# A change to a kernel

A Trainium2 kernel in raw Bass. Each change is traced through the code before it is run; then its result is given, and at the end why.

## The kernel

This version passes the check below. Parts that the changes do not touch are left out, as marked.

~~~python
from contextlib import ExitStack
import concourse.bass as bass
from concourse import mybir
F32 = mybir.dt.float32
F32R = mybir.dt.float32r
BF16 = mybir.dt.bfloat16
I32 = mybir.dt.int32
U32 = mybir.dt.uint32
ALU = mybir.AluOpType
ACT = mybir.ActivationFunctionType
AX_X = mybir.AxisListType.X
EPS = 1e-5
ROUND = 12582912.0
NOWHERE = 1048576.0
LOWEST = -3.0e38
def gnn_moe(nc, x, src, dst, gnn_w, gnn_b, gate_w, re_w1, re_b1, re_w2, re_b2, se_w1, se_b1, se_w2, se_b2, out):
    N, D = x.shape
    NE = src.shape[0]
    E, _, F = re_w1.shape
    SH = se_w1.shape[0]
    TOP = 4
    KC = D // 128
    J = 4
    P = 125
    T = N // P
    G = T // J
    GN = P * J
    NB = NE // P
    K = 5
    NS = NB // K
    SB = K * P
    MC = E * F // 128
    SF = SH * F
    SH0 = 128 - SF
    LN = 13
    XS = 4
# ... lines 37 to 42 left out
    with ctx:
        def sb(name, shape, dt=F32, scope=ctx):
            return scope.enter_context(nc.sbuf_tensor(name, shape, dt))
        def sem(name):
            return ctx.enter_context(nc.semaphore(name))
        ps = ctx.enter_context(nc.psum_tensor("ps", [128, 8, 512], F32))
        in_place = ExitStack()
        low_rows = [sb(f"low_rows{i}", [128, J, D], F32R, in_place) for i in range(XS)]
        in_place.close()
        x_tile = [sb(f"x_tile{i}", [128, J, D]) for i in range(XS)]
        b1 = sb("b1", [128, MC + 1])
        ident = sb("ident", [128, 128])
        expert_of = sb("expert_of", [128, MC, 128], F32R)
        neg_half = sb("neg_half", [128, NB])
        half, inv_128, eps4, zero4 = sb("half", [128, J]), sb("inv_128", [128, J]), sb("eps4", [128, J]), sb("zero4", [128, J])
        dis, dis2x2 = sb("dis", [128, T]), sb("dis2x2", [128, T])
        s_node = sb("s_node", [128, T])
        table_row = sb("table_row", [128, T], U32)
        gb, w_sum, beta = sb("gb", [128, KC]), sb("w_sum", [128, KC]), sb("beta", [128, KC])
        early = ExitStack()
        at_src = sb("at_src", [128, NE], F32, early)
        a_src = sb("a_src", [128, NB, P], BF16, early)
        b_src = sb("b_src", [128, NB, T], BF16, early)
        a_dst16 = sb("a_dst16", [128, NB, P], BF16, early)
        picked = sb("picked", [128, NB, T], F32, early)
# ... lines 68 to 73 left out
        quot = sb("quot", [128, 2, NB], F32, early)
        quot_r = sb("quot_r", [128, 2, NB], F32, early)
        rest = sb("rest", [128, 2, NB], F32, early)
        deg = sb("deg", [128, T], F32, early)
# ... lines 78 to 85 stand in the diff
        not_before = sb("not_before", [128, SB], F32, early)
        node_f = sb("node_f", [128, 2, NB], F32, early)
        node_u = sb("node_u", [128, 2, NB], U32, early)
        deg_src = sb("deg_src", [128, NB], F32, early)
        dis_src = sb("dis_src", [128, NB], F32, early)
        degree = sb("degree", [128, T], F32, early)
        dis2 = sb("dis2", [128, T], F32, early)
# ... lines 93 to 95 left out
        kept = sb("kept", [128, NS, T], F32, early)
        newest = sb("newest", [128, NS, T], F32, early)
        no_edge = sb("no_edge", [128, T], F32, early)
        prior_f = sb("prior_f", [128, 2, NB], F32, early)
        prior_row = sb("prior_row", [128, NB], U32, early)
        with ExitStack() as in_place:
            low_more = sb("low_more", [128, NB - XS * J, D], F32R, in_place)
        x_more = sb("x_more", [128, NB - XS * J, D], F32, early)
        e_hi = sb("e_hi", [128, 2, K, D], F32R, early)
        same = sb("same", [128, 2, (K * (K + 1) // 2) * P], F32R, early)
        sums = sb("sums", [128, 2, K, D], F32, early)
# ... lines 107 to 132 stand in the diff
        st2, sc2 = sb("st2", [128, J, 6]), sb("sc2", [128, LN, J])
        lg = sb("lg", [128, J, E + TOP])
        top8 = sb("top8", [128, J, 8])
        left = sb("left", [128, J, E + TOP])
# ... lines 137 to 142 stand in the diff
        deg_counted, deg_ready, deg_looked, deg_src_ready = (
            sem("deg_counted"), sem("deg_ready"), sem("deg_looked"), sem("deg_src_ready"))
        same_ready, last_ready, last_spread, newest_ready = (
            sem("same_ready"), sem("last_ready"), sem("last_spread"), sem("newest_ready"))
# ... lines 147 to 153 stand in the diff
        e_stats_ready, e_mv_ready, e_scalars, e_normed = sem("e_stats_ready"), sem("e_mv_ready"), sem("e_scalars"), sem("e_normed")
        e_split_hi, e_split_lo, e_summed = sem("e_split_hi"), sem("e_split_lo"), sem("e_summed")
        prior_clear, prior_in, sum_ready, table_in = sem("prior_clear"), sem("prior_in"), sem("sum_ready"), sem("table_in")
        x_loaded = [sem(f"x_loaded{i}") for i in range(XS)]
        stored = [sem(f"stored{i}") for i in range(XS)]
        u_zeroed, u_in, idx_copied = sem("u_zeroed"), sem("u_in"), sem("idx_copied")
        st1_done, ln1_done = sem("st1_done"), sem("ln1_done")
        z_scaled, z_ready, z_turned = sem("z_scaled"), sem("z_ready"), sem("z_turned")
        zT_hi_ok, zT_lo_ok = sem("zT_hi_ok"), sem("zT_lo_ok")
        gnn_done, x1_done = sem("gnn_done"), sem("x1_done")
        st2_done, ln2_done = sem("st2_done"), sem("ln2_done")
        xn_ready, xn_turned = sem("xn_ready"), sem("xn_turned")
        xT_hi_ok, xT_lo_ok = sem("xT_hi_ok"), sem("xT_lo_ok")
        ffn1_done, act_done = sem("ffn1_done"), sem("act_done")
        lg_turned, gated, tanh_done = sem("lg_turned"), sem("gated"), sem("tanh_done")
        comb_turned, h_hi_ok, h_lo_ok = sem("comb_turned"), sem("h_hi_ok"), sem("h_lo_ok")
        spread, weighed = sem("spread"), sem("weighed")
        ffn2_done, out_ready = sem("ffn2_done"), sem("out_ready")
# ... lines 172 to 177 left out
        W_BANK = [6, 7, 6, 7]
# ... lines 179 to 182 left out
        def f32(ap):
            return ap.bitcast(F32)
# ... lines 185 to 195 left out
        def edge_rows(b):
            return x_tile[b // J][0:P, b % J, :] if b < XS * J else x_more[0:P, b - XS * J, :]
# ... lines 198 to 204 left out
        block = ctx.enter_context(nc.Block())
        @block.sync
        def _(sp):
            sp.dma_start(idx_rows[:, 0, :], src.rearrange("(b q) -> b q", q=P)).then_inc(idx_in, 16)
# ... lines 209 to 219 stand in the diff
                             re_w1[:, rows, :].rearrange("e p f -> p e f")).then_inc(w1_in, 16)
                sp.dma_start(w1_n[:, c, MC, SH0:128].rearrange("p (j f) -> p j f", f=F),
                             se_w1[:, rows, :].rearrange("j p f -> p j f")).then_inc(w1_in, 16)
            def write_sums(s):
                for b0, b1_ in ((0, 3), (3, K)):
                    sp.wait_ge(sum_ready, K * s + b1_)
                    rows_v = table[(K * s + b0) * P:(K * s + b1_) * P, :].rearrange("(i q) d -> q i d", q=P)
                    for rows in (slice(0, HALF), slice(HALF, P)):
                        sp.dma_start(rows_v[rows, :, :], sums[rows, s % 2, b0:b1_, :]).then_inc(table_in, 16)
            def load(k, u):
                g, slot, rnd = steps(k, u)
                after(sp, stored[slot], 32 * rnd)
                for rows in (slice(0, HALF), slice(HALF, P)):
                    sp.dma_start(x_tile[slot][rows, :, :].rearrange("p j d -> p (j d)"),
                                 x_v[rows, bass.ds(g * J * D, J * D)]).then_inc(x_loaded[slot], 16)
            def store(k, u):
                g, slot, rnd = steps(k, u)
                sp.wait_ge(out_ready, J * (g + 1))
                for rows in (slice(0, HALF), slice(HALF, P)):
                    sp.dma_start(out_v[rows, bass.ds(g * J * D, J * D)],
                                 x_tile[slot][rows, :, :].rearrange("p j d -> p (j d)")).then_inc(stored[slot], 16)
            def first():
                for s in range(NS):
# ... lines 243 to 250 stand in the diff
                        sp.dma_start(w2_n[0:E, MC, :], re_b2).then_inc(w2_in, 16)
                        sp.dma_start(w2_n[E:E + SH, MC, :], se_b2).then_inc(w2_in, 16)
                        sp.dma_start(w2_n[SH0:128, MC, :], se_w2.rearrange("j f d -> (j f) d")).then_inc(w2_in, 16)
            def body(k, u):
# ... lines 255 to 257 left out
            with sp.Fori(0, (G - XS) // XS) as k:
# ... lines 259 to 262 left out
            for slot in range(XS):
                sp.wait_ge(stored[slot], 32 * len(range(slot, G, XS)))
        @block.gpsimd
        def _(pool):
            gp = nc.gpsimd
            gp.memset(ident[:, :], 0.0).then_inc(consts, 1)
            gp.memset(expert_f[:, :, :], 0.0).then_inc(consts, 1)
            gp.memset(not_before[:, :], 1.0).then_inc(consts, 1)
            gp.memset(neg_half[:, :], -0.5).then_inc(consts, 1)
            gp.iota(row_iota[:, :], [[1, 128]], base=0, channel_multiplier=0).then_inc(consts, 1)
            gp.iota(edge_row[:, :], [[P, NB]], base=1, channel_multiplier=1).then_inc(consts, 1)
            gp.memset(half[:, :], 0.5).then_inc(consts, 1)
            gp.memset(inv_128[:, :], 4.0 / D).then_inc(consts, 1)
            gp.memset(eps4[:, :], 4.0 * EPS).then_inc(consts, 1)
            gp.memset(zero4[:, :], 0.0).then_inc(consts, 1)
# ... lines 278 to 287 left out
            gp.tensor_copy(expert_of[:, :, :], expert_f[:, :, :]).then_inc(consts, 1)
# ... lines 289 to 292 left out
            def edge_scalars(s):
# ... lines 294 to 296 left out
                gp.tensor_scalar(e_sc[0:P, 0, cols], e_mv[0:P, cols, 1], EPS, None, ALU.add).then_inc(e_scalars, 1)
                pool.wait_ge(e_scalars, at + 1)
                pool.wait_ge(deg_src_ready, 2 * (s + 1))
                gp.tensor_tensor(e_sc[0:P, 1, cols], e_sc[0:P, 0, cols], deg_src[0:P, cols], ALU.mult).then_inc(e_scalars, 1)
                pool.wait_ge(e_scalars, at + 2)
                gp.tensor_tensor(e_sc[0:P, 2, cols], e_sc[0:P, 1, cols], neg_half[0:P, cols], ALU.pow).then_inc(e_scalars, 1)
                pool.wait_ge(e_scalars, at + 3)
                gp.tensor_tensor(e_sc[0:P, 3, cols], e_sc[0:P, 2, cols], e_mv[0:P, cols, 0], ALU.mult).then_inc(e_scalars, 1)
                pool.wait_ge(e_scalars, at + 4)
                gp.tensor_scalar(e_sc[0:P, 4, cols], e_sc[0:P, 3, cols], -1.0, None, ALU.mult).then_inc(e_scalars, 1)
            def clear_prior(s):
                if s >= 2:
                    pool.wait_ge(table_in, 64 * (s - 1))
                gp.memset(sums[0:P, s % 2, :, :], 0.0).then_inc(prior_clear, 1)
            def gather_prior(s):
                pool.wait_ge(prior_clear, s)
                pool.wait_ge(prior_rows, 4 * s)
                pool.wait_ge(table_in, 64 * s)
                for i in range(K):
                    gp.indirect_dma_start(sums[0:P, s % 2, i, :], None, table[0:s * SB, :],
                                          bass.IndirectOffsetOnAxis(prior_row[0:P, K * s + i:K * s + i + 1], 0),
                                          bounds_check=s * SB - 1, oob_is_err=False).then_inc(prior_in, 16)
            def dis_quarter(n):
                cols = slice(n * NB, (n + 1) * NB)
                gp.tensor_tensor(dis[0:P, cols], degree[0:P, cols], neg_half[0:P, :], ALU.pow).then_inc(dis_ready, 1)
            pool.wait_ge(node_ready, 3)
            for b in range(3 * K):
                gather_edges(b)
            edge_scalars(0)
            for b in range(3 * K, NB):
# ... lines 327 to 343 stand in the diff
                tt(t[0:P, 1, :], stats[0:P, :, 1], stats[0:P, :, 4], ALU.subtract).then_inc(done, 1)
                tt(t[0:P, 2, :], stats[0:P, :, 2], stats[0:P, :, 5], ALU.add).then_inc(done, 1)
                pool.wait_ge(done, at + 3)
                tt(t[0:P, 3, :], t[0:P, 1, :], t[0:P, 1, :], ALU.mult).then_inc(done, 1)
                tt(t[0:P, 4, :], t[0:P, 2, :], inv_128[0:P, :], ALU.mult).then_inc(done, 1)
                tt(t[0:P, 5, :], t[0:P, 0, :], half[0:P, :], ALU.mult).then_inc(done, 1)
# ... lines 350 to 354 left out
                tt(t[0:P, 8, :], t[0:P, 7, :], neg_half[0:P, 0:J], ALU.pow).then_inc(done, 1)
            def ln1(k, u):
# ... lines 357 to 360 left out
                pool.wait_ge(st1_done, J * (g + 1))
                half_rstd(st1, sc1, ln1_done, at)
                pool.wait_ge(ln1_done, at + 9)
                gp.tensor_tensor(sc1[0:P, 9, :], sc1[0:P, 8, :], dis2x2[0:P, cols], ALU.mult).then_inc(ln1_done, 1)
                pool.wait_ge(ln1_done, at + 10)
                gp.tensor_tensor(sc1[0:P, 10, :], sc1[0:P, 9, :], sc1[0:P, 5, :], ALU.mult).then_inc(ln1_done, 1)
                pool.wait_ge(ln1_done, at + 11)
                pool.wait_ge(idx_copied, g + 1)
# ... lines 369 to 380 stand in the diff
                                          bounds_check=table_end, oob_is_err=False).then_inc(u_in, 16)
            def ln2(k, u):
                g, _, _ = steps(k, u)
# ... lines 384 to 388 left out
                gp.tensor_tensor(sc2[0:P, 9, :], sc2[0:P, 8, :], sc2[0:P, 8, :], ALU.add).then_inc(ln2_done, 1)
                pool.wait_ge(ln2_done, at + 10)
                gp.tensor_tensor(sc2[0:P, 10, :], sc2[0:P, 9, :], sc2[0:P, 5, :], ALU.mult).then_inc(ln2_done, 1)
# ... lines 392 to 401 stand in the diff
                fetch(k, u + 2)
                ln2(k, u + 1)
            def last(k, u):
# ... lines 405 to 408 left out
        def _(act):
            sc = nc.scalar
            def turn_evacuate(n, bank):
                act.wait_ge(at_turned, n + 1)
# ... lines 413 to 423 stand in the diff
                    act.wait_ge(e_normed, b + 1)
                    sc.activation(e_hi[0:P, s % 2, b - K * s, :], edge_rows(b), ACT.Copy).then_inc(e_split_hi, 1)
            for n in range(5):
                turn_evacuate(n, 3 + n)
            act.wait_ge(hot_ready, 3)
# ... lines 429 to 450 stand in the diff
                g, slot, _ = steps(k, u)
                act.wait_ge(ln1_done, LN * (g + 1))
                for j in range(J):
                    after(act, z_turned, J * (g - 1) + j + 1)
                    sc.activation(z_tile[0:P, j, :], x_tile[slot][0:P, j, :], ACT.Identity,
                                  bias=sc1[0:P, 11, j:j + 1], scale=sc1[0:P, 9, j:j + 1]).then_inc(z_scaled, 1)
            def scale2(k, u):
                g, slot, _ = steps(k, u)
                act.wait_ge(ln2_done, (LN - 1) * (g + 1))
                for j in range(J):
                    after(act, xn_turned, J * (g - 1) + j + 1)
                    sc.activation(xn_tile[0:P, j, :], x_tile[slot][0:P, j, :], ACT.Identity,
                                  bias=sc2[0:P, 11, j:j + 1], scale=sc2[0:P, 9, j:j + 1]).then_inc(xn_ready, 1)
            def z_hi(k, u, j):
                g, _, _ = steps(k, u)
                act.wait_ge(z_turned, J * g + j + 1)
                sc.activation(zT_hi[:, j, :, :].rearrange("p c q -> p (c q)"), ps[:, TR[j % 2], 0:KC * P],
                              ACT.Copy).then_inc(zT_hi_ok, 1)
            def xn_hi(k, u, j):
                g, _, _ = steps(k, u)
                act.wait_ge(xn_turned, J * g + j + 1)
                sc.activation(xT_hi[:, :, j, :], ps[:, TR[j % 2], 0:KC * P].rearrange("p (c q) -> p c q", q=P),
                              ACT.Copy).then_inc(xT_hi_ok, 1)
            def gelu(k, u, m):
# ... lines 475 to 477 left out
                sc.activation(hid[:, m, :], ps[:, BANK[1 + m], 0:GN], ACT.Gelu, bias=b1[:, m:m + 1]).then_inc(act_done, 1)
            def h_high(k, u, m):
                g, _, _ = steps(k, u)
                act.wait_ge(weighed, J * g + m + 1)
                sc.activation(h_hi[:, m, :], hid[:, m, :], ACT.Copy).then_inc(h_hi_ok, 1)
# ... lines 483 to 496 left out
            def body(k, u, more=2):
# ... lines 498 to 500 left out
                sc.activation(logits_f[0:E, :], ps[0:E, BANK[0], 0:GN], ACT.Copy).then_inc(act_done, 1)
                after(act, h_lo_ok, 6 * (g - 1) + 1)
                sc.activation(hid[SH0:128, MC, :], ps[SH0:128, BANK[0], 0:GN], ACT.Gelu,
                              bias=b1[SH0:128, MC:MC + 1]).then_inc(act_done, 1)
                act.wait_ge(act_done, 6 * g + 2)
                sc.activation(h_hi[SH0:128, MC, :], hid[SH0:128, MC, :], ACT.Copy).then_inc(h_hi_ok, 1)
# ... lines 507 to 533 left out
        def _(dve):
# ... lines 535 to 567 left out
            def edge_same(s):
                if s >= 2:
                    dve.wait_ge(e_summed, K * (s - 1))
                for i in range(K):
                    b, first, w = K * s + i, same_cols(i, i).start, (K - i) * P
                    v.scalar_tensor_tensor(out=same[0:P, s % 2, first:first + w], in0=dst_bc[0:P, b * P:b * P + w],
                                           scalar=node_f[0:P, 1, b:b + 1], in1=not_before[0:P, 0:w], op0=ALU.is_equal,
                                           op1=ALU.mult, accum_out=matches[0:P, b:b + 1]).then_inc(same_ready, 1)
            def edge_last(s):
                cols = slice(K * s, K * (s + 1))
                dve.wait_ge(same_ready, K * (s + 1))
                v.scalar_tensor_tensor(out=last_row[0:P, cols], in0=matches[0:P, cols], scalar=1.0, in1=edge_row[0:P, cols],
                                       op0=ALU.is_equal, op1=ALU.mult).then_inc(last_ready, 1)
                dve.wait_ge(last_ready, 2 * s + 1)
                v.tensor_tensor(b_last[0:P, cols, :], b_dst[0:P, cols, :], spread_over(last_row, s), ALU.mult).then_inc(last_ready, 1)
            def edge_newest(s):
                here = ps[0:P, 5, s * T:(s + 1) * T]
                dve.wait_ge(last_spread, s + 1)
                if s == 0:
                    v.tensor_copy(newest[0:P, 0, :], here).then_inc(newest_ready, 1)
                    return
                dve.wait_ge(newest_ready, 2 * s - 1)
                v.scalar_tensor_tensor(out=kept[0:P, s, :], in0=here, scalar=0.0, in1=newest[0:P, s - 1, :],
                                       op0=ALU.is_equal, op1=ALU.mult).then_inc(newest_ready, 1)
                dve.wait_ge(newest_ready, 2 * s)
                v.tensor_tensor(newest[0:P, s, :], here, kept[0:P, s, :], ALU.add).then_inc(newest_ready, 1)
            def prior_pick(s):
                cols = slice(K * s, K * (s + 1))
                at = 4 * (s - 1)
                dve.wait_ge(prior_looked, s)
                v.tensor_tensor(b_prior[0:P, cols, :], ps[0:P, 6 + (s - 1) % 2, 0:K * T].rearrange("p (b t) -> p b t", t=T),
                                b_dst[0:P, cols, :], ALU.mult).then_inc(prior_rows, 1)
                dve.wait_ge(prior_rows, at + 1)
                v.tensor_reduce(prior_f[0:P, 0, cols], b_prior[0:P, cols, :], AX_X, ALU.add).then_inc(prior_rows, 1)
                dve.wait_ge(prior_rows, at + 2)
                v.tensor_scalar(prior_f[0:P, 1, cols], prior_f[0:P, 0, cols], 0.0, NOWHERE, ALU.is_equal, ALU.mult).then_inc(prior_rows, 1)
                dve.wait_ge(prior_rows, at + 3)
                v.scalar_tensor_tensor(out=prior_row[0:P, cols], in0=prior_f[0:P, 0, cols], scalar=-1.0,
                                       in1=prior_f[0:P, 1, cols], op0=ALU.add, op1=ALU.add).then_inc(prior_rows, 1)
            def deg_pick(s):
                cols = slice(K * s, K * (s + 1))
                dve.wait_ge(deg_looked, s + 1)
                v.tensor_tensor(picked[0:P, cols, :], ps[0:P, s, 0:K * T].rearrange("p (b t) -> p b t", t=T),
                                b_src[0:P, cols, :], ALU.mult).then_inc(deg_src_ready, 1)
                dve.wait_ge(deg_src_ready, 2 * s + 1)
                v.tensor_reduce(deg_src[0:P, cols], picked[0:P, cols, :], AX_X, ALU.add).then_inc(deg_src_ready, 1)
            def edge_stats(s):
                dve.wait_ge(xe_in[s], 16 * K)
                for b in range(K * s, K * (s + 1)):
                    v.bn_stats(e_stats[0:P, b, :], edge_rows(b)).then_inc(e_stats_ready, 1)
# ... lines 618 to 620 left out
            def edge_lo(s):
                for b in range(K * s, K * (s + 1)):
                    dve.wait_ge(e_split_hi, b + 1)
                    v.tensor_tensor(low_edge_rows(b), edge_rows(b), f32(e_hi[0:P, s % 2, b - K * s, :]),
                                    ALU.subtract).then_inc(e_split_lo, 1)
            def edge_add(s):
                dve.wait_ge(prior_in, 16 * K * s)
                for i in range(K):
                    dve.wait_ge(e_summed, K * s + i + 1)
                    v.tensor_tensor(sums[0:P, s % 2, i, :], ps[0:P, i, :], sums[0:P, s % 2, i, :], ALU.add).then_inc(sum_ready, 1)
            dve.wait_ge(bc_in, 16)
            dve.wait_ge(consts, 12)
            edge_same(0)
            edge_last(0)
# ... lines 635 to 641 stand in the diff
            dve.wait_ge(deg_src_ready, 2 * NS)
            dve.wait_ge(consts, 14)
# ... lines 644 to 651 stand in the diff
            edge_newest(1)
# ... lines 653 to 693 stand in the diff
            v.tensor_tensor(dis2x2[0:P, :], dis2[0:P, :], dis2[0:P, :], ALU.add).then_inc(s_ready, 1)
# ... lines 695 to 712 stand in the diff
                after(dve, ln1_done, LN * g)
                for j in range(J):
                    v.bn_stats(st1[0:P, j, :], x_tile[slot][0:P, j, :]).then_inc(st1_done, 1)
            def add_edges(k, u):
                g, _, _ = steps(k, u)
                dve.wait_ge(u_in, 64 * (g + 1))
                for j in range(J):
                    dve.wait_ge(z_scaled, J * g + j + 1)
                    v.scalar_tensor_tensor(out=z_tile[0:P, j, :], in0=u_tile[0:P, j, :], scalar=sc1[0:P, 12, j:j + 1],
                                           in1=z_tile[0:P, j, :], op0=ALU.mult, op1=ALU.add).then_inc(z_ready, 1)
            def z_low(k, u, j):
                g, _, _ = steps(k, u)
                dve.wait_ge(zT_hi_ok, J * g + j + 1)
                hi = zT_hi[:, j, :, :].rearrange("p c q -> p (c q)")
                v.tensor_tensor(zT_lo[:, j, :, :].rearrange("p c q -> p (c q)"), ps[:, TR[j % 2], 0:KC * P], f32(hi),
                                ALU.subtract).then_inc(zT_lo_ok, 1)
            def xn_low(k, u, j):
                g, _, _ = steps(k, u)
                dve.wait_ge(xT_hi_ok, J * g + j + 1)
                v.tensor_tensor(xT_lo[:, :, j, :], ps[:, TR[j % 2], 0:KC * P].rearrange("p (c q) -> p c q", q=P),
                                f32(xT_hi[:, :, j, :]), ALU.subtract).then_inc(xT_lo_ok, 1)
            def residual1(k, u, j):
                g, slot, _ = steps(k, u)
                x_j = x_tile[slot][0:P, j, :]
# ... lines 737 to 742 left out
                v.bn_stats(st2[0:P, j, :], x_j).then_inc(st2_done, 1)
# ... lines 744 to 748 left out
            def weigh(k, u, m):
# ... lines 750 to 752 left out
                v.tensor_tensor(hid[:, m, :], ps[:, SPREAD[m % 2], 0:GN], hid[:, m, :], ALU.mult).then_inc(weighed, 1)
            def h_low(k, u, m):
                g, _, _ = steps(k, u)
                dve.wait_ge(h_hi_ok, 6 * g + 3 + m)
                v.tensor_tensor(h_lo[:, m, :], hid[:, m, :], f32(h_hi[:, m, :]), ALU.subtract).then_inc(h_lo_ok, 1)
            def wide(col):
                return col.unsqueeze(2).to_broadcast((P, J, E))
            def gate_probs(k, u):
# ... lines 761 to 764 left out
                v.tensor_copy(lg[0:P, :, 0:E], ps[0:P, SMALL, :].rearrange("p (j e) -> p j e", e=128)[:, :, 0:E]).then_inc(gated, 1)
                dve.wait_ge(gated, at + 1)
                v.tensor_reduce(gs[0:P, 4, :], lg[0:P, :, 0:E], AX_X, ALU.max).then_inc(gated, 1)
                for j in range(J):
                    v.max(top8[0:P, j, :], lg[0:P, j, 0:E]).then_inc(gated, 1)
                dve.wait_ge(gated, at + 6)
                v.tensor_tensor(gt[0:P, 0], lg[0:P, :, 0:E], wide(gs[0:P, 4, :]), ALU.subtract).then_inc(gated, 1)
                v.memset(top8[0:P, :, TOP:8], LOWEST).then_inc(gated, 1)
            def gate_combine(k, u):
# ... lines 774 to 776 left out
                v.tensor_scalar(gt[0:P, 2], gt[0:P, 1], -1.0, 1.0, ALU.mult, ALU.add).then_inc(gated, 1)
# ... lines 778 to 780 left out
                v.scalar_tensor_tensor(out=gt[0:P, 4], in0=gt[0:P, 1], scalar=1.0, in1=gt[0:P, 3],
                                       op0=ALU.add, op1=ALU.mult).then_inc(gated, 1)
# ... lines 783 to 787 left out
                v.scalar_tensor_tensor(out=gt[0:P, 5], in0=gt[0:P, 4], scalar=-1.0, in1=wide(gs[0:P, 1, :]),
                                       op0=ALU.add, op1=ALU.mult).then_inc(gated, 1)
                for j in range(J):
                    v.match_replace(left[0:P, j, :], top8[0:P, j, :], lg[0:P, j, :], -LOWEST).then_inc(gated, 1)
                dve.wait_ge(tanh_done, 2 * g + 2)
                v.tensor_scalar(gt[0:P, 7], gt[0:P, 6], -1.0, 1.0, ALU.mult, ALU.add).then_inc(gated, 1)
# ... lines 794 to 796 left out
                v.scalar_tensor_tensor(out=gt[0:P, 9], in0=gt[0:P, 6], scalar=1.0, in1=gt[0:P, 8],
                                       op0=ALU.add, op1=ALU.mult).then_inc(gated, 1)
                dve.wait_ge(gated, at + 21)
                v.scalar_tensor_tensor(out=gt[0:P, 10], in0=left[0:P, :, 0:E], scalar=-LOWEST, in1=gt[0:P, 9],
                                       op0=ALU.is_equal, op1=ALU.mult).then_inc(gated, 1)
                dve.wait_ge(gated, at + 22)
                v.tensor_reduce(gs[0:P, 2, :], gt[0:P, 10], AX_X, ALU.add).then_inc(gated, 1)
                dve.wait_ge(gated, at + 23)
                v.reciprocal(gs[0:P, 3, :], gs[0:P, 2, :]).then_inc(gated, 1)
# ... lines 806 to 812 stand in the diff
                stats1(0, 1)
                for j in range(J):
                    residual1(0, 0, j)
# ... lines 816 to 820 left out
            def body(k, u, more=2):
                g, _, _ = steps(k, u)
                if more == 2:
                    stats1(k, u + 2)
                gate_probs(k, u)
                dve.wait_ge(h_hi_ok, 6 * g + 1)
                v.tensor_tensor(h_lo[SH0:128, MC, :], hid[SH0:128, MC, :], f32(h_hi[SH0:128, MC, :]),
                                ALU.subtract).then_inc(h_lo_ok, 1)
# ... lines 829 to 834 left out
                v.tensor_tensor(h_lo[0:E + SH, MC, :], ps[0:E + SH, SMALL, 0:GN], f32(h_hi[0:E + SH, MC, :]),
                                ALU.subtract).then_inc(h_lo_ok, 1)
# ... lines 837 to 870 left out
        def _(pe):
# ... lines 872 to 903 left out
            def spread_last(s):
                if s == 0:
                    pe.wait_ge(at_ready, 9)
                    pe.wait_ge(a_dst_ready, 1)
                pe.wait_ge(last_ready, 2 * s + 2)
                for i in range(K):
                    b = K * s + i
                    op = t.matmul(ps[0:P, 5, s * T:(s + 1) * T], a_dst[0:P, b, :], b_last[0:P, b, :], start=i == 0, stop=i == K - 1)
                op.then_inc(last_spread, 1)
            def look_prior(s):
                pe.wait_ge(newest_ready, 2 * s - 1)
                if s == 1:
                    pe.wait_ge(at_ready, 10)
                if s == 3:
                    pe.wait_ge(prior_rows, 1)
                for i in range(K):
                    b = K * s + i
                    op = t.matmul(ps[0:P, 6 + (s - 1) % 2, i * T:(i + 1) * T], at_dst[0:P, b * P:(b + 1) * P],
                                  newest[0:P, s - 1, :], start=True, stop=True)
                op.then_inc(prior_looked, 1)
            def sum_edges(s):
                for i in range(K):
                    pe.wait_ge(same_ready, K * s + i + 1)
                    pe.wait_ge(e_split_lo, K * s + i + 1)
                    if s:
                        pe.wait_ge(sum_ready, K * (s - 1) + i + 1)
                    elif i < NS:
                        pe.wait_ge(deg_src_ready, 2 * i + 1)
                    for i2 in range(i + 1):
                        for low in range(2):
                            rhs = low_edge_rows(K * s + i2) if low else e_hi[0:P, s % 2, i2, :]
# ... lines 935 to 964 stand in the diff
                if j >= 2:
                    pe.wait_ge(zT_lo_ok, J * g + j - 1)
                else:
                    after(pe, xT_lo_ok, J * (g - 2) + j + 3)
                for c in range(KC):
                    op = t.transpose(ps[:, TR[j % 2], c * P:(c + 1) * P], z_tile[0:P, j, c * 128:(c + 1) * 128],
                                     ident[0:P, 0:P])
                op.then_inc(z_turned, 1)
            def turn_xn(k, u, j, more):
# ... lines 974 to 979 left out
                for c in range(KC):
                    op = t.transpose(ps[:, TR[j % 2], c * P:(c + 1) * P], xn_tile[0:P, j, c * 128:(c + 1) * 128],
                                     ident[0:P, 0:P])
# ... lines 983 to 1017 left out
            def ffn2(k, u, j, more):
# ... lines 1019 to 1025 left out
                for m in order:
# ... lines 1027 to 1029 left out
                    for lhs, rhs in passes(h_hi, h_lo, w2_hi, w2_lo):
# ... lines 1031 to 1034 left out
            def turn_logits(k, u):
# ... lines 1036 to 1038 left out
                for j in range(J):
                    op = t.transpose(ps[0:P, SMALL, j * 128:(j + 1) * 128], logits_f[:, j * P:(j + 1) * P], ident[:, :])
                op.then_inc(lg_turned, 1)
            def turn_comb(k, u):
                g, _, _ = steps(k, u)
                pe.wait_ge(gated, GATE * (g + 1))
                for j in range(J):
                    op = t.transpose(ps[0:E + SH, SMALL, j * P:(j + 1) * P], comb[0:P, j, :], ident[0:P, 0:P])
                op.then_inc(comb_turned, 1)
            def spread_comb(k, u, m):
# ... lines 1049 to 1053 left out
                else:
                    after(pe, weighed, J * (g - 1) + m + 3)
                for n, part in enumerate((h_hi, h_lo)):
                    op = t.matmul(ps[:, SPREAD[m % 2], 0:GN], expert_of[:, m, :], part[:, MC, :], start=n == 0, stop=n == 1)
# ... lines 1058 to 1064 stand in the diff
                    gnn(0, 0, j, steady=False)
                for j in range(J):
                    turn_z(0, 1, j)
                for j in range(J):
# ... lines 1069 to 1125 left out
~~~

## The check

Each version is built for the chip and then run in the instruction-level simulator with its race detector on. The run must end, and the outputs must be finite and agree with the reference within bounds. A version can fail by a data race, a semaphore race, a deadlock, NaN or inf, wrong values, a read of memory that it has not written, or a refusal by the build. The simulator fills memory that was never written with NaN and refuses most reads of bytes that still belong to an earlier tile.

## Change 1, to the kernel above

~~~diff
--- before.py
+++ after.py
@@ -78,8 +78,8 @@
         filler = sb("filler", [128, 320], F32, early)
         at_dst = sb("at_dst", [128, NE], F32, early)
         a_dst = sb("a_dst", [128, NB, P], F32, early)
+        b_norm = sb("b_norm", [128, NB, T], F32, early)
         b_dst = sb("b_dst", [128, NB, T], F32, early)
-        b_norm = sb("b_norm", [128, NB, T], F32, early)
         b_last = sb("b_last", [128, NB, T], F32, early)
         b_prior = sb("b_prior", [128, NB, T], F32, early)
         dst_bc = sb("dst_bc", [128, NE], I32, early)
@@ -107,26 +107,18 @@
         e_stats = sb("e_stats", [128, NB, 6], F32, early)
         e_mv = sb("e_mv", [128, NB, 2], F32, early)
         e_sc = sb("e_sc", [128, 5, NB], F32, early)
+        wn = sb("wn", [128, KC, D], F32, early)
+        gate_n = sb("gate_n", [E, D], F32, early)
         early.close()
         wg_lo = sb("wg_lo", [128, KC, D], F32R)
         with ExitStack() as as_read:
             w1_n = sb("w1_n", [128, KC, MC + 1, 128], F32, as_read)
         w1_lo = sb("w1_lo", [128, KC, MC + 1, 128], F32R)
-        with ExitStack() as as_read:
-            wn = sb("wn", [128, KC, D], F32, as_read)
-            gate_n = sb("gate_n", [E, D], F32, as_read)
         w1_hi = sb("w1_hi", [128, KC, MC + 1, 128], F32R)
         wg_hi = sb("wg_hi", [128, KC, D], F32R)
         with ExitStack() as as_read:
             w2_n = sb("w2_n", [128, MC + 1, D], F32, as_read)
         w2_lo, w2_hi = sb("w2_lo", [128, MC + 1, D], F32R), sb("w2_hi", [128, MC + 1, D], F32R)
-        u_tile = sb("u_tile", [128, J, D])
-        z_tile = sb("z_tile", [128, J, D])
-        zT_hi, zT_lo = sb("zT_hi", [128, J, KC, P], F32R), sb("zT_lo", [128, J, KC, P], F32R)
-        xn_tile = sb("xn_tile", [128, J, D])
-        xT_hi, xT_lo = sb("xT_hi", [128, KC, J, P], F32R), sb("xT_lo", [128, KC, J, P], F32R)
-        hid = sb("hid", [128, MC + 1, GN])
-        h_hi, h_lo = sb("h_hi", [128, MC + 1, GN], F32R), sb("h_lo", [128, MC + 1, GN], F32R)
         logits_f = sb("logits_f", [128, GN])
         row_idx = sb("row_idx", [128, J], U32)
         st1, sc1 = sb("st1", [128, J, 6]), sb("sc1", [128, LN, J])
@@ -137,6 +129,13 @@
         gt = sb("gt", [128, 12, J, E])
         gs = sb("gs", [128, 5, J])
         comb = sb("comb", [128, J, E + SH])
+        u_tile = sb("u_tile", [128, J, D])
+        z_tile = sb("z_tile", [128, J, D])
+        zT_hi, zT_lo = sb("zT_hi", [128, J, KC, P], F32R), sb("zT_lo", [128, J, KC, P], F32R)
+        xn_tile = sb("xn_tile", [128, J, D])
+        xT_hi, xT_lo = sb("xT_hi", [128, KC, J, P], F32R), sb("xT_lo", [128, KC, J, P], F32R)
+        hid = sb("hid", [128, MC + 1, GN])
+        h_hi, h_lo = sb("h_hi", [128, MC + 1, GN], F32R), sb("h_lo", [128, MC + 1, GN], F32R)
         idx_in, bc_in, w_in, w1_in, w2_in = sem("idx_in"), sem("bc_in"), sem("w_in"), sem("w1_in"), sem("w2_in")
         consts, copied, idx_turned, node_ready = sem("consts"), sem("copied"), sem("idx_turned"), sem("node_ready")
         hot_ready, at_turned, at_ready, a_dst_ready = sem("hot_ready"), sem("at_turned"), sem("at_ready"), sem("a_dst_ready")
@@ -147,7 +146,7 @@
         prior_looked, prior_rows, rows_ready = sem("prior_looked"), sem("prior_rows"), sem("rows_ready")
         dis_src_ready, dis_ready, b_norm_ready, s_summed, s_ready = (
             sem("dis_src_ready"), sem("dis_ready"), sem("b_norm_ready"), sem("s_summed"), sem("s_ready"))
-        w1_clear, w2_clear, b1_clear = sem("w1_clear"), sem("w2_clear"), sem("b1_clear")
+        main_free, w1_clear, w2_clear, b1_clear = sem("main_free"), sem("w1_clear"), sem("w2_clear"), sem("b1_clear")
         wsum_ready, w_biased, w_turned, w_hi, w_lo, gate_in, halved, cleared = (
             sem("wsum_ready"), sem("w_biased"), sem("w_turned"), sem("w_hi"), sem("w_lo"), sem("gate_in"), sem("halved"), sem("cleared"))
         xe_in = [sem(f"xe_in{s}") for s in range(NS)]
@@ -209,11 +208,12 @@
             sp.dma_start(idx_rows[:, 1, :], dst.rearrange("(b q) -> b q", q=P)).then_inc(idx_in, 16)
             sp.dma_start(dst_bc[0:P, :], dst.rearrange("(a e) -> a e", a=1).to_broadcast((P, NE))).then_inc(bc_in, 16)
             sp.dma_start(b1[:, 0:MC], re_b1.rearrange("(m a) f -> (a f) m", m=MC), allow_slow_non_contiguous=True).then_inc(w_in, 16)
+            sp.dma_start(wn[:, :, :], gnn_w.rearrange("(c p) i -> p c i", p=128)).then_inc(w_in, 16)
+            sp.dma_start(gate_n[:, :], gate_w).then_inc(w_in, 16)
+            sp.dma_start(gb[:, :], gnn_b.rearrange("(c p) -> p c", p=128), allow_slow_non_contiguous=True).then_inc(w_in, 16)
             sp.wait_ge(b1_clear, 1)
             sp.dma_start(b1[SH0:128, MC:MC + 1], se_b1.rearrange("j (f a) -> (j f) a", a=1), allow_slow_non_contiguous=True).then_inc(w_in, 16)
             sp.wait_ge(w1_clear, 1)
-            sp.dma_start(wn[:, :, :], gnn_w.rearrange("(c p) i -> p c i", p=128)).then_inc(w_in, 16)
-            sp.dma_start(gate_n[:, :], gate_w).then_inc(w_in, 16)
             for c in range(KC):
                 rows = slice(c * 128, (c + 1) * 128)
                 sp.dma_start(w1_n[:, c, 0:MC, :].rearrange("p m (a f) -> p (m a) f", f=F),
@@ -243,8 +243,6 @@
                     write_sums(s)
                     sp.wait_ge(e_summed, K * (s + 1))
                     load(0, s)
-                    if s == 0:
-                        sp.dma_start(gb[:, :], gnn_b.rearrange("(c p) -> p c", p=128), allow_slow_non_contiguous=True).then_inc(w_in, 16)
                     if s == NS - 2:
                         sp.wait_ge(w2_clear, 1)
                         sp.dma_start(w2_n[:, 0:MC, :], re_w2.rearrange("(m a) f d -> (a f) m d", m=MC)).then_inc(w2_in, 16)
@@ -327,17 +325,18 @@
                 gather_edges(b)
             edge_scalars(1)
             clear_prior(1)
+            gp.tensor_tensor(dis_src[0:P, :], deg_src[0:P, :], neg_half[0:P, :], ALU.pow).then_inc(dis_src_ready, 1)
             edge_scalars(2)
             gather_prior(1)
             clear_prior(2)
             edge_scalars(3)
-            gp.tensor_tensor(dis_src[0:P, :], deg_src[0:P, :], neg_half[0:P, :], ALU.pow).then_inc(dis_src_ready, 1)
+            dis_quarter(0)
             gather_prior(2)
             clear_prior(3)
-            dis_quarter(0)
+            dis_quarter(1)
+            dis_quarter(2)
             gather_prior(3)
-            for n in range(1, T // NB):
-                dis_quarter(n)
+            dis_quarter(3)
             def half_rstd(stats, t, done, at):
                 tt = gp.tensor_tensor
                 tt(t[0:P, 0, :], stats[0:P, :, 1], stats[0:P, :, 4], ALU.add).then_inc(done, 1)
@@ -369,12 +368,14 @@
                 pool.wait_ge(u_zeroed, g + 1)
                 gp.tensor_tensor(sc1[0:P, 11, :], s_node[0:P, cols], sc1[0:P, 10, :], ALU.subtract).then_inc(ln1_done, 1)
                 gp.tensor_tensor(sc1[0:P, 12, :], dis[0:P, cols], zero4[0:P, :], ALU.add).then_inc(ln1_done, 1)
-            def fetch(k, u):
+            def fetch(k, u, table_full=True):
                 g, _, _ = steps(k, u)
                 after(pool, z_ready, J * g)
                 gp.tensor_copy(row_idx[0:P, :], table_row[0:P, bass.ds(g * J, J)]).then_inc(idx_copied, 1)
                 gp.memset(u_tile[0:P, :, :], 0.0).then_inc(u_zeroed, 1)
                 ln1(k, u)
+                if not table_full:
+                    pool.wait_ge(table_in, 64 * NS)
                 for j in range(J):
                     gp.indirect_dma_start(u_tile[0:P, j, :], None, table,
                                           bass.IndirectOffsetOnAxis(row_idx[0:P, j:j + 1], 0),
@@ -392,10 +393,10 @@
                 pool.wait_ge(ln2_done, at + 11)
                 gp.tensor_tensor(sc2[0:P, 11, :], zero4[0:P, :], sc2[0:P, 10, :], ALU.subtract).then_inc(ln2_done, 1)
             def first():
-                pool.wait_ge(table_in, 64 * NS)
                 pool.wait_ge(rows_ready, 2)
+                pool.wait_ge(main_free, 1)
                 pool.wait_ge(s_ready, 4)
-                fetch(0, 0)
+                fetch(0, 0, table_full=False)
                 fetch(0, 1)
                 ln2(0, 0)
             def body(k, u):
@@ -413,11 +414,12 @@
                 at = at_src if n < 5 else at_dst
                 cols = slice(n % 5 * GN, (n % 5 + 1) * GN)
                 sc.activation(at[0:P, cols], ps[0:P, bank, 0:GN], ACT.Copy).then_inc(at_ready, 1)
-            def split_hi_edges(s):
+            def normalise(s):
                 act.wait_ge(e_scalars, 5 * (s + 1))
                 for b in range(K * s, K * (s + 1)):
                     sc.activation(edge_rows(b), edge_rows(b), ACT.Identity,
                                   bias=e_sc[0:P, 4, b:b + 1], scale=e_sc[0:P, 2, b:b + 1]).then_inc(e_normed, 1)
+            def high(s):
                 if s >= 2:
                     act.wait_ge(e_summed, K * (s - 1))
                 for b in range(K * s, K * (s + 1)):
@@ -429,22 +431,29 @@
             sc.activation(a_dst[0:P, :, :], a_dst16[0:P, :, :], ACT.Copy).then_inc(a_dst_ready, 1)
             for n in range(5, 10):
                 turn_evacuate(n, 5 + (n - 5) % 3)
-            split_hi_edges(0)
-            split_hi_edges(1)
+            normalise(0)
+            high(0)
+            normalise(1)
             for i in range(K):
                 act.wait_ge(e_summed, i + 1)
                 sc.activation(sums[0:P, 0, i, :], ps[0:P, i, :], ACT.Copy).then_inc(sum_ready, 1)
-            split_hi_edges(2)
+            high(1)
+            normalise(2)
+            high(2)
             act.wait_ge(wsum_ready, 3)
             for c in range(KC):
                 sc.activation(wn[:, c, :], wn[:, c, :], ACT.Identity, bias=beta[:, c:c + 1]).then_inc(w_biased, 1)
-            split_hi_edges(3)
-            for c in range(KC):
-                act.wait_ge(w_turned, c + 1)
+            normalise(3)
+            high(3)
+            def wg_high(c):
+                act.wait_ge(w_turned, c + 2)
                 sc.activation(wg_hi[:, c, :], ps[:, W_BANK[c], :], ACT.Copy).then_inc(w_hi, 1)
-            act.wait_ge(w_turned, KC + 1)
+            wg_high(0)
+            wg_high(1)
             act.wait_ge(gate_in, 1)
             sc.activation(w1_hi[:, :, :, :], w1_n[:, :, :, :], ACT.Copy).then_inc(w_hi, 1)
+            wg_high(2)
+            wg_high(3)
             act.wait_ge(halved, 1)
             sc.activation(w2_hi[:, :, :], w2_n[:, :, :], ACT.Copy).then_inc(w_hi, 1)
             def scale1(k, u):
@@ -635,7 +644,9 @@
             edge_stats(0)
             for s in range(NS):
                 deg_pick(s)
+            edge_newest(0)
             edge_stats(1)
+            edge_lo(0)
             edge_same(1)
             dve.wait_ge(at_ready, 6)
             dve.wait_ge(a_dst_ready, 1)
@@ -644,8 +655,6 @@
             dve.wait_ge(at_turned, 10)
             v.memset(w1_n[:, :, MC, E:SH0], 0.0).then_inc(w1_clear, 1)
             edge_last(1)
-            edge_newest(0)
-            edge_lo(0)
             prior_pick(1)
             edge_stats(2)
             edge_lo(1)
@@ -653,41 +662,33 @@
             edge_same(2)
             edge_last(2)
             prior_pick(2)
+            dve.wait_ge(dis_src_ready, 1)
+            v.tensor_tensor(b_norm[0:P], b_dst[0:P], dis_src[0:P, :].unsqueeze(2).to_broadcast((P, NB, T)), ALU.mult).then_inc(b_norm_ready, 1)
+            edge_add(1)
             edge_stats(3)
+            edge_lo(2)
             dve.wait_ge(w_in, 80)
             v.tensor_reduce(w_sum[:, :], wn[:, :, :], AX_X, ALU.add).then_inc(wsum_ready, 1)
             dve.wait_ge(wsum_ready, 1)
             v.tensor_tensor(w_sum[:, :], gb[:, :], w_sum[:, :], ALU.subtract).then_inc(wsum_ready, 1)
             dve.wait_ge(wsum_ready, 2)
             v.tensor_scalar(beta[:, :], w_sum[:, :], 1.0 / D, None, ALU.mult).then_inc(wsum_ready, 1)
-            edge_add(1)
-            edge_lo(2)
             edge_newest(2)
             edge_same(3)
             edge_last(3)
+            edge_add(2)
             prior_pick(3)
-            edge_add(2)
             edge_newest(3)
+            dve.wait_ge(prior_looked, NS - 1)
+            dve.wait_ge(last_spread, NS)
+            dve.wait_ge(s_summed, 1)
+            v.memset(w2_n[0:SH0, MC, :], 0.0).then_inc(w2_clear, 1)
             edge_lo(3)
-            dve.wait_ge(dis_src_ready, 1)
-            v.tensor_tensor(b_norm[0:P], b_dst[0:P], dis_src[0:P, :].unsqueeze(2).to_broadcast((P, NB, T)), ALU.mult).then_inc(b_norm_ready, 1)
             dve.wait_ge(newest_ready, 2 * NS - 1)
             v.tensor_scalar(no_edge[0:P, :], newest[0:P, NS - 1, :], 0.0, NOWHERE, ALU.is_equal, ALU.mult).then_inc(rows_ready, 1)
             dve.wait_ge(rows_ready, 1)
             v.scalar_tensor_tensor(out=table_row[0:P, :], in0=newest[0:P, NS - 1, :], scalar=-1.0, in1=no_edge[0:P, :],
                                    op0=ALU.add, op1=ALU.add).then_inc(rows_ready, 1)
-            dve.wait_ge(prior_rows, 4 * (NS - 1))
-            dve.wait_ge(s_summed, 1)
-            v.memset(w2_n[0:SH0, MC, :], 0.0).then_inc(w2_clear, 1)
-            for c in range(KC):
-                dve.wait_ge(w_hi, c + 1)
-                v.tensor_tensor(wg_lo[:, c, :], ps[:, W_BANK[c], :], f32(wg_hi[:, c, :]), ALU.subtract).then_inc(w_lo, 1)
-            dve.wait_ge(w_turned, KC + 1)
-            dve.wait_ge(w1_in, 16 * 2 * KC)
-            v.tensor_copy(w1_n[:, :, MC, 0:E], ps[:, 7, 0:KC * E].rearrange("p (c e) -> p c e", e=E)).then_inc(gate_in, 1)
-            dve.wait_ge(w_hi, KC + 1)
-            v.tensor_tensor(w1_lo[:, :, :, :], w1_n[:, :, :, :], f32(w1_hi[:, :, :, :]), ALU.subtract).then_inc(w_lo, 1)
-            edge_add(3)
             dve.wait_ge(dis_ready, T // NB)
             v.tensor_tensor(dis2[0:P, :], dis[0:P, :], dis[0:P, :], ALU.mult).then_inc(s_ready, 1)
             dve.wait_ge(s_ready, 1)
@@ -695,18 +696,35 @@
             v.tensor_tensor(kept[0:P, 0, :], ps[0:P, 5, NS * T:(NS + 1) * T], dis[0:P, :], ALU.mult).then_inc(s_ready, 1)
             dve.wait_ge(s_ready, 3)
             v.tensor_tensor(s_node[0:P, :], kept[0:P, 0, :], dis2[0:P, :], ALU.add).then_inc(s_ready, 1)
+            dve.wait_ge(s_summed, 1)
+            dve.wait_ge(prior_rows, 4 * (NS - 1))
+            v.memset(lg[0:P, :, E:E + TOP], LOWEST).then_inc(main_free, 1)
+            def wg_low(c):
+                dve.wait_ge(w_hi, c + 1 if c < 2 else c + 2)
+                v.tensor_tensor(wg_lo[:, c, :], ps[:, W_BANK[c], :], f32(wg_hi[:, c, :]), ALU.subtract).then_inc(w_lo, 1)
+            dve.wait_ge(w_turned, 1)
+            dve.wait_ge(w1_in, 16 * 2 * KC)
+            v.tensor_copy(w1_n[:, :, MC, 0:E], ps[:, 5, 400:400 + KC * E].rearrange("p (c e) -> p c e", e=E)).then_inc(gate_in, 1)
+            wg_low(0)
+            wg_low(1)
+            dve.wait_ge(x_loaded[0], 32)
+            for j in range(J):
+                v.bn_stats(st1[0:P, j, :], x_tile[0][0:P, j, :]).then_inc(st1_done, 1)
+            edge_add(3)
+            dve.wait_ge(w_hi, 3)
+            v.tensor_tensor(w1_lo[:, :, :, :], w1_n[:, :, :, :], f32(w1_hi[:, :, :, :]), ALU.subtract).then_inc(w_lo, 1)
+            wg_low(2)
+            wg_low(3)
             dve.wait_ge(w2_in, 64)
             v.tensor_scalar(w2_n[SH0:128, MC, :], w2_n[SH0:128, MC, :], 1.0 / SH, None, ALU.mult).then_inc(halved, 1)
             dve.wait_ge(w_hi, KC + 2)
             v.tensor_tensor(w2_lo[:, :, :], w2_n[:, :, :], f32(w2_hi[:, :, :]), ALU.subtract).then_inc(w_lo, 1)
             dve.wait_ge(table_in, 64 * NS)
-            dve.wait_ge(s_ready, 4)
             v.memset(f32(h_hi[:, MC, :]), 0.0).then_inc(cleared, 1)
             v.memset(f32(h_lo[:, MC, :]), 0.0).then_inc(cleared, 1)
-            v.memset(lg[0:P, :, E:E + TOP], LOWEST).then_inc(cleared, 1)
             v.memset(logits_f[:, :], 0.0).then_inc(cleared, 1)
             v.memset(comb[0:P, :, E:E + SH], 1.0 / SH).then_inc(cleared, 1)
-            dve.wait_ge(cleared, 5)
+            dve.wait_ge(cleared, 4)
             def stats1(k, u):
                 g, slot, rnd = steps(k, u)
                 dve.wait_ge(x_loaded[slot], 32 * (rnd + 1))
@@ -806,7 +824,6 @@
                 dve.wait_ge(gated, at + 24)
                 v.tensor_tensor(comb[0:P, :, 0:E], gt[0:P, 10], wide(gs[0:P, 3, :]), ALU.mult).then_inc(gated, 1)
             def first():
-                stats1(0, 0)
                 add_edges(0, 0)
                 for j in range(J):
                     z_low(0, 0, j)
@@ -935,30 +952,35 @@
                             op = t.matmul(ps[0:P, i, :], same[0:P, s % 2, same_cols(i2, i)], rhs,
                                           start=i2 == 0 and not low, stop=i2 == i and low == 1)
                     op.then_inc(e_summed, 1)
+            def turn_w(c):
+                for o in range(KC):
+                    op = t.transpose(ps[:, W_BANK[c], o * 128:(o + 1) * 128], wn[:, o, c * 128:(c + 1) * 128], ident[:, :])
+                op.then_inc(w_turned, 1)
             spread_last(0)
-            for s in range(NS):
-                if s + 1 < NS:
-                    look_prior(s + 1)
-                sum_edges(s)
-                if s + 1 < NS:
-                    spread_last(s + 1)
+            look_prior(1)
+            sum_edges(0)
+            spread_last(1)
+            look_prior(2)
+            sum_edges(1)
+            spread_last(2)
             pe.wait_ge(b_norm_ready, 1)
             for b in range(NB):
                 op = t.matmul(ps[0:P, 5, NS * T:(NS + 1) * T], a_dst[0:P, b, :], b_norm[0:P, b, :], start=b == 0, stop=b == NB - 1)
             op.then_inc(s_summed, 1)
+            sum_edges(2)
+            look_prior(3)
+            spread_last(3)
             pe.wait_ge(w_biased, KC)
             for c in range(KC):
-                if c >= 2:
-                    pe.wait_ge(w_lo, c - 1)
-                else:
-                    pe.wait_ge(prior_rows, 4 * (NS - 1))
-                for o in range(KC):
-                    op = t.transpose(ps[:, W_BANK[c], o * 128:(o + 1) * 128], wn[:, o, c * 128:(c + 1) * 128], ident[:, :])
-                op.then_inc(w_turned, 1)
-            pe.wait_ge(w_lo, KC)
-            for c in range(KC):
-                op = t.transpose(ps[:, 7, c * E:(c + 1) * E], gate_n[:, c * 128:(c + 1) * 128], ident[0:E, 0:E])
+                op = t.transpose(ps[:, 5, 400 + c * E:400 + (c + 1) * E], gate_n[:, c * 128:(c + 1) * 128], ident[0:E, 0:E])
             op.then_inc(w_turned, 1)
+            pe.wait_ge(prior_rows, 4 * (NS - 2) + 1)
+            turn_w(0)
+            turn_w(1)
+            sum_edges(3)
+            for c in (2, 3):
+                pe.wait_ge(w_lo, c - 1)
+                turn_w(c)
             def turn_z(k, u, j):
                 g, _, _ = steps(k, u)
                 pe.wait_ge(z_ready, J * g + j + 1)
@@ -1058,7 +1080,7 @@
                 op.then_inc(spread, 1)
             def first():
                 pe.wait_ge(w_lo, KC + 2)
-                pe.wait_ge(cleared, 5)
+                pe.wait_ge(cleared, 4)
                 for j in range(J):
                     turn_z(0, 0, j)
                 for j in range(J):
~~~

### Trace

1. Hunks in order.
- `b_norm` and `b_dst` swap places in `early`.
- `wn`, `gate_n` move into `early`, no longer under `w1_hi`; `u_tile` to `h_lo` move behind `comb`.
- New semaphore `main_free`.
- SP: `wn`, `gate_n`, `gb` loads (`w_in`) move before `b1_clear`/`w1_clear`.
- Pool: `dis_src` pow moves behind `clear_prior(1)`; `dis_quarter` calls are spread; the `table_in` wait moves inside `fetch`; `first` waits `main_free`.
- ACT: `split_hi_edges` splits into `normalise` and `high`; `w_hi` order becomes wg0, wg1, w1, wg2, wg3, w2.
- DVE: reordered; `b_norm` earlier; `w2_clear` gets new waits; gate copy from bank 5 columns 400 on; group-0 `bn_stats` inlined; `lg` memset raises `main_free`; `cleared` 5 to 4.
- PE: `s_summed` group earlier; gate transposes first, into bank 5; `turn_w` in banks 6, 7, 6, 7.

2. Constants. `ps[0:P, i, :]` is added to a D-wide row, so D = 512, KC = 4. `edge_add(3)` is last, so NS = 4, NB = 20; four `dis_quarter` calls give T = 80. E is not printed.

3. Counters. `w_in`: `b1`, `wn`, `gate_n`, `gb`, `b1` shared = 80, equal to `dve.wait_ge(w_in, 80)`. `w_turned`: gate 1, `turn_w(c)` c+2, matching `act.wait_ge(w_turned, c + 2)`. `w_hi`: 1, 2, w1 = 3, then 4, 5, w2 = 6; `wg_low` waits 1, 2, 4, 5, `w1_lo` waits 3, `w2_lo` waits 6. `w_lo` 1 and 2 come from `wg_low(0)`, `wg_low(1)`, so `pe.wait_ge(w_lo, c - 1)` frees bank 6 for c = 2 and bank 7 for c = 3. Four memsets remain on `cleared`. All counts agree.

4. Deadlock? DVE `edge_newest(0)` needs `spread_last(0)`, which needs `at_ready` 9 from ACT evacuations waiting on PE turns; the PE lines before it are left out. Pool `dis_src` precedes `edge_scalars(2)`; DVE `b_norm` follows `prior_pick(2)`; PE `s_summed` needs only it. `sum_edges(2)` needs `edge_same(2)`, `edge_lo(2)`, `edge_add(1)`, all ahead of `edge_same(3)`. ACT order `high(2)`, bias (`wsum_ready` 3, after `edge_lo(2)`), `normalise(3)`, `high(3)` is consistent. `edge_add(2)` needs `gather_prior(2)`: `table_in` 128 from `write_sums(1)`, after `edge_add(1)`. `gather_prior(3)` needs `prior_rows` 12; `dis_quarter(3)` follows, and DVE waits for it after `prior_pick(3)`. `x_loaded[0]` comes from `load(0, 0)`. `load(0, 3)` needs `e_summed` 20 from `sum_edges(3)`, which needs `edge_lo(3)`. No cycle appears in the printed lines.

5. `dis_src` read of `deg_src`. The pow reads all 20 columns after `edge_scalars(1)`, whose wait is `deg_src_ready` 4, covering columns 0 to 9 only. Is the rest ordered? `edge_scalars(1)` uses `e_mv` of set 1, written in `edge_stats(1)`, which DVE issues after all four `deg_pick`. The last reduce raises `deg_src_ready` to 8, and no printed wait on 8 stands before `edge_stats(1)`; `dve.wait_ge(deg_src_ready, 2 * NS)` comes after `edge_same(1)`. `edge_scalars(2)` would be behind that wait, `edge_scalars(1)` is not. Pool therefore knows only that a later DVE instruction completed. The Trainium skill, PSUM — Partial Sum Buffer, states that the VectorE queue is strict FIFO, and several DVE instructions lie between, so completion of the later one covers the reduce. Lines 294 to 296 and 618 to 620, with the `e_mv_ready` waits, are left out. This link is the thinnest so far but holds by queue order.

6. Bank 5. Writers from `spread_last(0)` to the gate transposes: `spread_last(s)` columns 80s to 80s+79, `s_summed` columns 320 to 399, gate from 400. The same page states that two engines on one bank and quadrant collide even at disjoint columns. Each PE write against each DVE read:
- `spread_last(1)` follows `look_prior(1)` (`newest_ready` 1): `edge_newest(0)` done.
- `spread_last(2)` follows `look_prior(2)` (`newest_ready` 3): set 1 done.
- The `s_summed` group follows `spread_last(2)`. `edge_newest(2)` waits for PE only through `last_spread` 3, but stands after `edge_lo(2)` and the `wsum` chain. PE issues the group after `b_norm_ready` 1. Does anything printed make DVE wait for `s_summed` before `edge_newest(2)`? In DVE order between `b_norm` and it: `edge_add(1)` waits `e_summed` 6 to 10, from `sum_edges(1)`, earlier than the group; `edge_lo(2)` waits ACT `high(2)`, which waits `e_summed` 5 and `e_normed`. The first `dve.wait_ge(s_summed, 1)` is after `edge_newest(3)`. PE does not wait for `newest_ready` 5 until `look_prior(3)`, after the group. So the read of columns 160 to 239 and the 20 matmuls into columns 320 to 399, partitions 0 to 124 of bank 5, are unordered.

7. Is step 6 new? In the passing version PE ran `spread_last(3)`, then waited `b_norm_ready`, which DVE raised after `edge_newest(3)`; all reads of bank 5 were complete before the group. The change removes that order.

8. Bank 5, gate transposes. PE runs `spread_last(3)` (`last_spread` 4), waits `w_biased` 4, and transposes into `ps[:, 5, 400:...]`. `w_biased` depends on `wsum_ready` 3 only, raised before `edge_newest(2)`. `edge_newest(3)` reads columns 240 to 319 after `last_spread` 4; PE holds only `last_ready` 8 and `newest_ready` 5, both earlier in DVE order. The later read of columns 320 to 399 into `kept` precedes `dve.wait_ge(w_turned, 1)`. Both reads are unordered against the transposes: a second bank conflict. The data stay intact, since a first matmul clears bits only and each group is closed.

9. Banks 6 and 7. `look_prior(3)` writes bank 6, read by the first instruction of `prior_pick(3)`, `prior_rows` 9; `4 * (NS - 2) + 1` = 9 guards `turn_w(0)`. Bank 7 was read at count 5. Closed.

10. Aliased SBUF. `lg`, `row_idx`, `st1`, `sc1`, `u_tile` now overlay other `early` buffers, and Pool writes them before `table_in` 256, guarded by `main_free` (`s_summed` 1, `prior_rows` 12). `w1_hi` and `wg_hi` are written after `w_turned` 2, while `sum_edges(3)` may still read `same` and `e_hi`; `wn` at the end of `early` may underlie late buffers. `w2_clear` waits for the last readers of `at_dst`/`a_dst`. Lines 68 to 73 and 93 to 95 are left out, so the offsets and the space total cannot be formed; `early` grows by 10 KiB.

11. Weighing. Counts agree and no cycle is found. The unordered bank-5 pairs of steps 6 and 8 rest on printed lines; that of step 6 was ordered before the change, those of step 8 are new with it, since the gate went to bank 7; the columns are disjoint, so the finding depends on the bank rule. Step 5 and the overlays of step 10 could also show as races if they fail. The forecast is a data race, first between the `s_summed` matmuls and `edge_newest(2)`, then between the gate transposes and `edge_newest(3)`.

Verdict before the run: it fails with a data race (chance of passing: 25 in 100).

### Result

The version failed with a data race.

~~~text
PsumBankConflict: PSUM bank conflict (core 0): DVE READ(ps) and the earlier PE WRITE(ps) both use PSUM bank 5, partitions 0-31, and nothing orders them: the earlier instruction is PE instruction #187 and engine DVE is only synchronized with PE instructions through #167.
Prior Instruction I-3792 :  PE Matmult out=[dt.float32@ps_set+2880:[[4096, 125], [1, 80]]] in=[dt.float32@b_norm_set+1520:[[1600, 125], [1, 80]], dt.float32@a_dst_set+2375:[[2500, 125], [1, 125]]] start_tensor_calc=False stop_tensor_calc=True tile_size=(128, 128) tile_position=(0, 0)  update:S[s_summed]++1
Current Instruction I-2158 : DVE TensorScalarPtr wait:S[newest_ready]>=3 out=[dt.float32@kept_set+160:[[320, 125], [1, 80]]] in=[dt.float32@ps_set+2720:[[4096, 125], [1, 80]], 0, dt.float32@newest_set+80:[[320, 125], [1, 80]]] op0=AluOpType.is_equal reverse0=False op1=AluOpType.mult reverse1=False apply_transpose=False is_tensor_scalar_addr=False is_scalar_tensor_tensor=True is_tensor_tensor_scan=False negate_second_output=False  update:S[newest_ready]++1
~~~

## Trying a fix

Step 6 found this: PE #187 is the `s_summed` matmul at bank 5, column 320; the DVE read is `edge_newest(2)` at column 160, synchronized only through PE #167. Step 8's later gate writes also need order, against `edge_newest(3)` and the `kept` read.

~~~diff
--- before.py
+++ after.py
@@ -965,4 +965,5 @@
             spread_last(2)
             pe.wait_ge(b_norm_ready, 1)
+            pe.wait_ge(newest_ready, 4)
             for b in range(NB):
                 op = t.matmul(ps[0:P, 5, NS * T:(NS + 1) * T], a_dst[0:P, b, :], b_norm[0:P, b, :], start=b == 0, stop=b == NB - 1)
@@ -972,4 +973,5 @@
             spread_last(3)
             pe.wait_ge(w_biased, KC)
+            pe.wait_ge(s_ready, 3)
             for c in range(KC):
                 op = t.transpose(ps[:, 5, 400 + c * E:400 + (c + 1) * E], gate_n[:, c * 128:(c + 1) * 128], ident[0:E, 0:E])
~~~

`newest_ready` 4 marks the bank 5 read of `edge_newest(2)`, which needs only earlier PE work. `s_ready` 3 marks the last bank 5 read before the gate transposes; its chain through `dis_quarter(3)` and `edge_lo(3)` needs neither `turn_w` nor `sum_edges(3)`. No buffer or count changes. The remaining risk is a hidden overlap in the moved SBUF buffers, or a left-out wait, which weighs less than the two closed conflicts. Chance of passing: 82 in 100.

The patched version failed with a data race.

~~~text
PsumBankConflict: PSUM bank conflict (core 0): PE WRITE(ps) and the earlier DVE READ(ps) both use PSUM bank 5, partitions 0-31, and nothing orders them: the earlier instruction is DVE instruction #122 and engine PE is only synchronized with DVE instructions through #121. Two engines may not access one 2048-byte PSUM bank within the same 32-partition quadrant at the same time, reads included and whether or not their bytes overlap (here partitions 0-124 on DVE and 0-124 on PE): the bank is one single-ported RAM per partition and the hardware does not arbitrate. On trn2 the NEFF runs to completion and NRT reports TRAINIUM_NC_ERROR_TYPE_PSUM_COLLISION (NRT_EXEC_COMPLETED_WITH_ERR, code 1004), a colliding read can return corrupted data and a colliding Activation or DVE write is mostly dropped; measured for every pairing of a PE write, an Activation read or write and a DVE read or write in one block, clean across quadrants and across banks. Order the two with a semaphore wait, or put them on different banks. (neuron-cc's scheduler fences such pairs, in a pass concourse does not run; Tile s
~~~

### A second try, on top of the first

The first try named the right fault, but its patch fell short by one count. The conflict now runs from an earlier DVE read, #122, to a PE write in bank 5, with PE synchronized through DVE #121; the message is cut after that. `edge_newest(2)` reads `here` twice: `scalar_tensor_tensor` raises `newest_ready` to 4, then `tensor_tensor(newest, here, kept)` reads the same columns and raises it to 5. The added wait for 4 covers only the first read, so the `s_summed` matmuls may run beside the second. #121 and #122 fit that pair. The group must wait for 5, the count that `look_prior(3)` already takes. The other wait is sound: `s_ready` 3 comes from the `kept` product itself, later in the DVE queue than both reads of `edge_newest(3)`. `prior_pick` and `deg_pick` read PSUM once, in the instruction whose count is used.

~~~diff
--- before.py
+++ after.py
@@ -965,5 +965,5 @@
             spread_last(2)
             pe.wait_ge(b_norm_ready, 1)
-            pe.wait_ge(newest_ready, 4)
+            pe.wait_ge(newest_ready, 5)
             for b in range(NB):
                 op = t.matmul(ps[0:P, 5, NS * T:(NS + 1) * T], a_dst[0:P, b, :], b_norm[0:P, b, :], start=b == 0, stop=b == NB - 1)
~~~

Count 5 follows both reads of `edge_newest(2)`, and its second instruction waits only for the first, so no new wait cycle arises. `spread_last(3)` already follows the same count, and the gate transposes follow `s_ready` 3. What remains is a hidden overlap among the moved SBUF buffers, whose offsets rest on left-out lines, or a fault behind this one; both look less likely than a pass. Chance of passing: 85 in 100.

The patched version passed the check.

The pass confirms that count 5 orders both reads of `edge_newest(2)` before the group (not run on a chip). The `s_ready` 3 wait was tested in no run alone. The first try's "`newest_ready` 4 marks the bank 5 read" is false, as the second try says: there are two. The patch cures, but gives up overlap: `sum_edges(2)` waits behind count 5, and `turn_w(0)` and `sum_edges(3)` behind `s_ready` 3. Placing the group right behind `look_prior(3)`, ahead of `spread_last(3)`, would need no added wait for 5, since `look_prior(3)` takes it; this was not run.

## Why change 1 failed

The rule comes from the Trainium skill, PSUM — Partial Sum Buffer: two engines may not touch one bank and quadrant at once, even at disjoint columns. In the original kernel DVE raised `b_norm_ready` only after `edge_newest(3)`, and PE transposed the gate into bank 7, not bank 5.

A chip would be harmed where the two overlap: the PSUM page reports a collision error and mostly wrong values for the reader (not run on a chip).

The trace in hindsight. Step 6 decided it and named the reported pair, but counted one read: `edge_newest(2)` reads `here` in both of its instructions, which is where the first try fell short. Step 10 is false in "Pool writes them": Pool writes `row_idx`, `sc1` and `u_tile`, but DVE writes `lg` (the memset that raises `main_free`) and `st1` (`bn_stats`). Step 8 is false in "The data stay intact": the PSUM page says colliding reads mostly return wrong data.

The second fault of step 8 was reported in no run, and no run tested it alone. The patched version's pass settles the doubts of steps 5 and 10 for the simulator only. Steps 4, 5 and 10 rested on left-out lines.

To carry over. When a matmul group or transpose is moved earlier and shares a PSUM bank with other column ranges, list every VectorE or ScalarE access to that bank in the 32-partition quadrants that it writes, and find the wait that orders it against the moved write, in one direction or the other; disjoint columns give no protection. Where a helper reads the bank in several instructions, wait for the count that its last read, or a later compute instruction of its engine, raises.
